# A change to a kernel

A Trainium2 kernel in raw Bass. Each change is traced through the code before it is run; then its result is given, and at the end why.

## The inputs

From the reference program:

~~~python
kernel_name = 'mk_adaln_d1_jaxref_r4_6be65d'
~~~

The reference program's inputs, by name, type and shape:

~~~text
L0_attn_x: float32 [2, 2048, 256]
L0_attn_Wq: float32 [256, 256]
L0_attn_Wk: float32 [256, 256]
L0_attn_Wv: float32 [256, 256]
L0_attn_Wo: float32 [256, 256]
L0_ffn_w1s: float32 [256, 1024]
L0_ffn_w2s: float32 [256, 1024]
L0_ffn_w3s: float32 [1024, 256]
L0_ffn_W1: float32 [8, 256, 1024]
L0_ffn_W2: float32 [8, 256, 1024]
L0_ffn_W3: float32 [8, 1024, 256]
L0_ffn_Wg: float32 [256, 8]
L0_c: float32 [2, 256]
L0_wmod: float32 [256, 1536]
~~~

## The kernel

This version passes the check below. Parts that the changes do not touch are left out, as marked.

~~~python
import concourse.bass as bass
from concourse import mybir
from contextlib import ExitStack
F32 = mybir.dt.float32
F32R = mybir.dt.float32r
BF16 = mybir.dt.bfloat16
F16 = mybir.dt.float16
I32 = mybir.dt.int32
U32 = mybir.dt.uint32
ALU = mybir.AluOpType
ACT = mybir.ActivationFunctionType
AX = mybir.AxisListType
ds = bass.ds
P = 128
B, S, D = 2, 2048, 256
T = B * S
# ... lines 17 to 21 left out
CHUNKS = T // P
TILE = 256
SUB = TILE // P
# ... lines 25 to 30 left out
RING = 3
# ... lines 32 to 36 left out
class OwnOrder:
    def __init__(self, eng, sem, passed=0):
        self.eng, self.sem, self.passed, self.n = eng, sem, passed, 0
    def __call__(self, ins):
        ins.then_inc(self.sem, 1)
        self.n += 1
    def wait(self):
        self.eng.wait_ge(self.sem, self.passed + self.n)
    def step(self, ins):
        self(ins)
        self.wait()
# ... lines 48 to 50 left out
    def sb(self, name, shape, dtype=F32):
        return self.stack.enter_context(self.nc.sbuf_tensor(name, shape, dtype))
    def ps(self, name, shape):
        return self.stack.enter_context(self.nc.psum_tensor(name, shape, F32))
    def sem(self, name):
        return self.stack.enter_context(self.nc.semaphore(name))
def rsqrt(nc, order, y, variance, v, t, g):
    n = y.shape[-1]
    order.step(nc.gpsimd.tensor_tensor(v, variance, g.eps[:, 0:n], ALU.add))
    order(nc.gpsimd.tensor_tensor(y, v, g.minus_half[:, 0:n], ALU.pow))
    order.step(nc.gpsimd.tensor_tensor(v, v, g.minus_half[:, 0:n], ALU.mult))
    for i in range(1):
        order.step(nc.gpsimd.tensor_tensor(t, y, y, ALU.mult))
        order.step(nc.gpsimd.tensor_tensor(t, t, v, ALU.mult))
        order.step(nc.gpsimd.tensor_tensor(t, t, g.three_halves[:, 0:n], ALU.add))
        last = nc.gpsimd.tensor_tensor(y, y, t, ALU.mult)
    return last
def apart(nc, g, cell=0):
    nc.vector.tensor_copy(g.scrap[:, cell:cell + 1], g.scrap[:, 1:2])
def setup(nc, g, dram):
    with ExitStack() as stack:
        t = Tensors(nc, stack)
        cond = t.sb("cond", [P, KD, B])
        cond_e = t.sb("cond_e", [P, KD, B])
        cond_silu = t.sb("cond_silu", [P, KD, B])
        cond_wide, wmod = g.cond_wide, g.wmod
        wqkv = t.sb("wqkv", [P, KD, 3 * D])
        zeros = g.zeros
        number = t.sb("number", [P, CHUNKS], I32)
        col_ps = t.ps("col_ps", [P, 512])
        cond_in, wmod_in, wq_in = (t.sem(n) for n in ("cond_in", "wmod_in", "wq_in"))
        act_done, col_done = (t.sem(n) for n in ("s_act_done", "s_col_done"))
        silu_done, dve_own, pool_own, zeroed = (
            t.sem(n) for n in ("silu_done", "s_dve_own", "s_pool_own", "zeroed"))
        pad_out = g.pad_out
        with nc.Block() as block:
            @block.sync
            def _(sp):
# ... lines 89 to 100 left out
                sp.dma_start(dram["qk"].rearrange("a f t -> (a f) t")[:, 0:P].rearrange("(m p) t -> p m t", p=P),
                             zeros[:, 0:1, 0:P].broadcast_to([P, 8, P])).then_inc(pad_out, 16)
# ... lines 103 to 107 left out
            def _(pool):
                order = OwnOrder(pool, pool_own)
# ... lines 110 to 113 left out
                order.step(nc.gpsimd.iota(number[:], pattern=[[P, CHUNKS]], base=0, channel_multiplier=1))
                order(nc.gpsimd.tensor_copy(g.x[:, :, D], number[:]))
                for b in range(B):
                    order(nc.gpsimd.memset(g.x[:, b * CHUNKS // B:(b + 1) * CHUNKS // B, D + 1:XROW], float(b)))
# ... lines 118 to 120 left out
                order(nc.gpsimd.memset(g.scrap[:], 0.0))
# ... lines 122 to 151 left out
            def _(dve):
                order = OwnOrder(dve, dve_own)
                dve.wait_ge(act_done, 1)
                order.step(nc.vector.tensor_scalar(cond_e[:], cond_e[:], 1.0, None, ALU.add))
                order.step(nc.vector.reciprocal(cond_e[:], cond_e[:]))
                order.step(nc.vector.tensor_tensor(cond_silu[:], cond[:], cond_e[:], ALU.mult))
                nc.vector.tensor_copy(
                    cond_wide[:], cond_silu[:].unsqueeze(3).broadcast_to([P, KD, B, P])).then_inc(silu_done, 1)
                dve.wait_ge(col_done, 1)
                cols = col_ps[:, 0:2 * KD * B].rearrange("p (s m b) -> p s m b", s=2, m=KD)
                order(nc.vector.tensor_copy(g.shift_a[:], cols[:, 0].rearrange("p m b -> p b m")))
                order(nc.vector.tensor_scalar(g.scale_a[:], cols[:, 1].rearrange("p m b -> p b m"),
                                              1.0, None, ALU.add))
                dve.wait_ge(act_done, 3)
                order(nc.vector.scalar_tensor_tensor(
                    g.wqkv_lo[:, :, 0:D], wqkv[:, :, 0:D], HD ** -0.5, g.wqkv_hi[:, :, 0:D].bitcast(F32),
                    ALU.mult, ALU.subtract))
                order(nc.vector.tensor_tensor(g.wqkv_lo[:, :, D:3 * D], wqkv[:, :, D:3 * D],
                                              g.wqkv_hi[:, :, D:3 * D].bitcast(F32), ALU.subtract))
                order.wait()
            @block.tensor
            def _(pe):
                pe.wait_ge(silu_done, 1)
                pe.wait_ge(wmod_in, 16)
                for n in range(2 * KD):
                    for k in range(KD):
                        last = nc.tensor.matmul(col_ps[:, n * B:(n + 1) * B], wmod[:, k, n * P:(n + 1) * P],
                                                cond_silu[:, k, :], start=(k == 0), stop=(k == KD - 1))
                last.then_inc(col_done, 1)
def load_tokens(sp, g, dram, m, u):
    sp.dma_start(g.x[:, ds(m * SUB, SUB), 0:D],
                 dram["x"][ds(m * TILE, TILE), :].rearrange("(s p) d -> p s d", p=P)).then_inc(g.x_in[u], 16)
def project(nc, g, dram):
    with ExitStack() as stack:
        t = Tensors(nc, stack)
        xn = t.sb("xn", [P, 2, SUB, D])
# ... lines 188 to 193 left out
        mean_var = t.sb("mean_var", [P, 2, SUB, 2])
        newv = t.sb("newv", [P, 2, SUB])
        rstd = t.sb("rstd", [P, 2, SUB])
        newt = t.sb("newt", [P, 2, SUB])
# ... lines 198 to 201 left out
        names = ("var_ready", "rstd_ready", "xn_ready", "h_transposed", "hi_ready", "lo_ready",
                 "qk_done", "v_done", "qk_hi", "qk_split", "v_0", "v_1", "v_rest_ready", "v_split", "rows_done", "rows_used", "dve_own",
                 "pool_own")
# ... lines 205 to 214 left out
        with nc.Block() as block:
            @block.sync
            def _(sp):
# ... lines 218 to 220 left out
                def body(n, u, k, last):
# ... lines 222 to 225 left out
                    sp.dma_start(dram["qk"].rearrange("a (m p) t -> p (a m) t", p=P)[:, :, ds(n * TILE + P, TILE)],
                                 qk[:, u].rearrange("p a m t -> p (a m) t").bitcast(F32)).then_inc(qk_out[u], 16)
                    sp.wait_ge(s["v_split"], n + 3)
                    sp.dma_start(dram["v"][ds(n * TILE + P, TILE), :].rearrange("(s p) c -> p s c", p=P),
# ... lines 230 to 238 left out
            def _(pool):
# ... lines 240 to 247 left out
                def find_rstd(m, u, passed):
                    order = OwnOrder(pool, s["pool_own"], passed)
                    pool.wait_ge(s["var_ready"], m + 1)
                    rsqrt(nc, order, rstd[:, u], mean_var[:, u, :, 1], newv[:, u], newt[:, u],
                          g).then_inc(s["rstd_ready"], 1)
# ... lines 253 to 256 left out
                def body(n, u, k, last):
# ... lines 258 to 260 left out
                    for c in range(SUB):
                        last_ins = nc.gpsimd.tensor_tensor(
                            v_rows[:, u, c, :, 2 * HD:3 * HD], v_rest[:, c].rearrange("p (h d) -> p h d", h=H),
                            v_rows[:, u, c, :, HD:2 * HD], ALU.subtract)
# ... lines 265 to 267 left out
            def _(act):
                def evacuate_h(m, u, batch):
                    act.wait_ge(s["h_transposed"], m + 1)
                    for kd in range(KD):
                        sc = g.scale_a[:].rearrange("p b m -> p (b m)")[:, ds(batch * KD + kd, 1)]
                        sh = g.shift_a[:].rearrange("p b m -> p (b m)")[:, ds(batch * KD + kd, 1)]
# ... lines 274 to 276 left out
                for b in range(B):
                    act.wait_ge(s["rows_done"], b + 1)
                    nc.scalar.activation(g.gate_a[:, b, :], qk_ps[:, b, 0, 0:D], ACT.Copy)
                    nc.scalar.activation(g.shift_b[:, b, :], qk_ps[:, b, 0, D:2 * D], ACT.Copy)
                    nc.scalar.activation(g.scale_b[:, b, :], qk_ps[:, b, 1, 0:D], ACT.Copy, bias=1.0)
# ... lines 282 to 284 left out
                def body(n, u, k, last):
                    if inside(last, 1):
                        evacuate_h(n + 1, 1 - u, (n + 1) // (STEPS // B))
# ... lines 288 to 300 left out
            def _(dve):
                def take_stats(m, u, k, passed):
                    order = OwnOrder(dve, s["dve_own"], passed)
                    dve.wait_ge(x_in[u], 16 * (k + 1))
                    apart(nc, g)
                    for c in range(SUB):
                        order(nc.vector.bn_stats(stats[:, u, c], g.x[:, ds(m * SUB + c, 1), 0:D].rearrange("p a d -> p (a d)")))
                    order.wait()
                    apart(nc, g, cell=2)
                    for c in range(SUB):
                        last_ins = nc.vector.bn_aggr(mean_var[:, u, c], stats[:, u, c])
                    last_ins.then_inc(s["var_ready"], 1)
                    return order.n
                def normalise(m, u):
                    dve.wait_ge(s["rstd_ready"], m + 1)
                    for c in range(SUB):
                        last_ins = nc.vector.tensor_scalar(
                            xn[:, u, c], g.x[:, ds(m * SUB + c, 1), 0:D].rearrange("p a d -> p (a d)"),
                            mean_var[:, u, c, 0:1], rstd[:, u, c:c + 1], ALU.subtract, ALU.mult)
                    last_ins.then_inc(s["xn_ready"], 1)
                def rest_of_h(m, u):
                    dve.wait_ge(s["hi_ready"], m + 1)
                    nc.vector.tensor_tensor(h_lo[:, u], h_t[:, u], h_hi[:, u].bitcast(F32),
                                            ALU.subtract).then_inc(s["lo_ready"], 1)
                per = take_stats(0, 0, 0, 0)
                take_stats(1, 1, 0, per)
                normalise(0, 0)
                take_stats(2, 0, 1, 2 * per)
                normalise(1, 1)
                rest_of_h(0, 0)
                def body(n, u, k, last):
                    if inside(last, 1):
                        rest_of_h(n + 1, 1 - u)
                    if inside(last, 2):
                        dve.wait_ge(s["h_transposed"], n + 1)
                        normalise(n + 2, u)
# ... lines 337 to 339 left out
                    for half in range(2):
                        last_ins = nc.vector.tensor_tensor(
                            qk[:, u, 1, 2 * half:2 * half + 2].rearrange("p m t -> p (m t)"), qk_ps[:, u, half],
                            qk[:, u, 0, 2 * half:2 * half + 2].rearrange("p m t -> p (m t)").bitcast(F32), ALU.subtract)
# ... lines 344 to 346 left out
                    nc.vector.tensor_tensor(
                        v_rest[:].rearrange("p c (h d) -> p c h d", h=H),
                        v_ps[:, u].rearrange("p c (h d) -> p c h d", h=H), v_rows[:, u, :, :, 0:HD],
                        ALU.subtract).then_inc(s["v_rest_ready"], 1)
# ... lines 351 to 355 left out
            def _(pe):
                def transpose_h(m, u):
                    pe.wait_ge(s["xn_ready"], m + 1)
                    for kd in range(KD):
                        for c in range(SUB):
                            last_ins = nc.tensor.transpose(h_ps[:, kd, c * P:(c + 1) * P],
                                                           xn[:, u, c, kd * P:(kd + 1) * P], g.ident[:])
                    last_ins.then_inc(s["h_transposed"], 1)
                pe.wait_ge(g.wmod_rest_in, 16)
                for b in range(B):
# ... lines 366 to 373 left out
                pe.wait_ge(s["rows_used"], B)
# ... lines 375 to 401 left out
def load_chunk(sp, g, dram, c, r):
    for part in range(4):
        rows = slice(part * HD, (part + 1) * HD)
        q = dram["qk"][part // 2, 0:D, ds(c * P + P, P)].rearrange("(h d) t -> d h t", d=HD)
        k = dram["qk"][part % 2, D:2 * D, ds(c * P, 2 * P)].rearrange("(h d) t -> d h t", d=HD)
        sp.dma_start(g.q_stack[rows, r].bitcast(F32), q).then_inc(g.qkv_in[r], 16)
        sp.dma_start(g.k_stack[rows, r].bitcast(F32), k).then_inc(g.qkv_in[r], 16)
    sp.dma_start(g.v_win[:, r], dram["v"][ds(c * P, 2 * P), :].rearrange("(w p) n -> p w n", p=P)
                 ).then_inc(g.qkv_in[r], 16)
def attend(nc, g, dram):
    with ExitStack() as stack:
        t = Tensors(nc, stack)
        q_stack, k_stack, v_win, qkv_in = g.q_stack, g.k_stack, g.v_win, g.qkv_in
        sign, size = (g.raw[:, i * B * D:(i + 1) * B * D].rearrange("p (b d) -> p b d", b=B) for i in range(2))
        neg_max = t.sb("neg_max", [P, RING, 2])
        probs = t.sb("probs", [P, 2, 2, 2 * P])
        pt_hi = t.sb("pt_hi", [P, 2, 4, P], F16)
        pt_lo = t.sb("pt_lo", [P, 2, 4, P], F16)
        inverse = t.sb("inverse_sums", [P, 2, PAIRS])
        att_raw = t.sb("att_raw", [P, 2, PAIRS, HD])
        att = t.sb("att", [P, 2, PAIRS, HD])
        att_t = t.sb("att_t", [P, KD, P])
        gated = t.sb("gated", [P, D])
        stats = t.sb("stats2", [P, 6])
        mean_var = t.sb("mean_var2", [P, 2])
        newv = t.sb("newv2", [P, 1])
# ... lines 428 to 434 stand in the diff
        pt_ps = t.ps("pt_ps", [P, 2, 512])
        o_ps = t.ps("o_ps", [P, 2, 512])
        rows_ps = t.ps("rows_ps", [P, 512])
        h_out = [t.sem(f"h_out{r}") for r in range(RING)]
# ... lines 439 to 445 stand in the diff
            for c in range(2):
                body(c, c % RING, c // RING)
            with eng.Fori(0, (CHUNKS - 5) // RING) as k:
                for v in range(RING):
                    body(2 + v + RING * k, (2 + v) % RING, k + (2 + v) // RING)
            for c in range(CHUNKS - 3, CHUNKS + 2):
                body(c, c % RING, c // RING)
        def within(c, back=0, ahead=0):
            return not isinstance(c, int) or back <= c < CHUNKS + back - ahead
        def flat(a):
            return a.rearrange("p a d -> p (a d)")
        with nc.Block() as block:
            @block.sync
            def _(sp):
                for c in range(1, RING):
                    for u in range(2):
                        stores = 2 if c < RING - 1 else STEPS // 2 + 1
# ... lines 463 to 465 left out
                def pad(name, width, c):
                    rows = dram[name].rearrange("(a s p) d -> p a s d", p=P, s=SUB)
                    sp.dma_start(rows[:, :, c], g.zeros[:, c:c + 1, 0:width].broadcast_to(
                        [P, SORTED // TILE, width])).then_inc(zero_out, 16)
                def body(c, r, turn):
                    if within(c, back=2):
                        sp.wait_ge(s["h_ready"], c - 1)
                        sp.dma_start(dram["h_rows"][ds((c - 2) * P, P), :], h[:, (r + 1) % RING, :]
                                     ).then_inc(h_out[(r + 1) % RING], 16)
                    if within(c, ahead=RING):
                        sp.wait_ge(s["pv_done"], PAIRS * (c + 1) + 2)
                        load_chunk(sp, g, dram, c + RING, r)
                    if isinstance(c, int) and c < 2:
                        pad("h_sorted", D, c)
                    if isinstance(c, int) and CHUNKS - 3 <= c < CHUNKS - 1:
                        pad("x_sorted", XROW, c - (CHUNKS - 3))
                    if isinstance(c, int) and c == CHUNKS - 1:
                        load_weights(sp, g, dram["w1s"], dram["w2s"], dram["w3s"], g.shared_in)
                chunks(body, sp)
                for r in range(RING):
                    sp.wait_ge(h_out[r], 16 * ((CHUNKS - 1 - r) // RING + 2))
                sp.wait_ge(zero_out, 16 * 2 * SUB)
            @block.gpsimd
            def _(pool):
                for name, n in (("p_transposed", 2), ("pv_done", 2), ("o_used", 2), ("att_transposed", 1),
                                ("logits_used", 2)):
# ... lines 492 to 517 stand in the diff
                def exps(n, p, r):
                    act.wait_ge(s["max_ready"], n + 1)
                    act.wait_ge(s["p_transposed"], n + 1)
                    for i in range(2):
                        ins = nc.scalar.activation(probs[:, p % 2, i], s_ps[:, r, i * 2 * P:(i + 1) * 2 * P],
                                                   ACT.Exp, bias=neg_max[:, r, i:i + 1])
                    ins.then_inc(s["exp_done"], 1)
                exps(0, 0, 0)
                def body(c, r, turn):
                    for p in range(PAIRS):
                        n = PAIRS * c + p
                        if within(c, ahead=(p == PAIRS - 1)):
                            exps(n + 1, p + 1, (PAIRS * r + p + 1) % RING)
                        if p == 3 and within(c, back=1):
                            act.wait_ge(s["att_transposed"], c + 1)
                            nc.scalar.activation(att_t[:].rearrange("p k t -> p (k t)"), rows_ps[:, 0:D],
                                                 ACT.Copy).then_inc(s["att_t_ready"], 1)
                        if p == 6 and within(c, back=2):
                            act.wait_ge(s["h_transposed"], c - 1)
                            nc.scalar.activation(h_t[:].rearrange("p k t -> p (k t)"), rows_ps[:, 0:D],
                                                 ACT.Copy).then_inc(s["h_t_ready"], 1)
                        if within(c):
# ... lines 540 to 545 left out
            def _(dve):
# ... lines 547 to 550 left out
                def sum_parts(c, half):
                    dve.wait_ge(s["pv_done"], PAIRS * c + 4 * half + 4 + 2)
                    o = o_ps[:, half, 0:PAIRS * VROW].rearrange("p (h c) -> p h c", h=PAIRS)
                    nc.vector.tensor_reduce(
                        att_raw[:, half], o[:, :, 0:3 * HD].rearrange("p h (a d) -> p h d a", a=3), AX.X, ALU.add)
                    nc.vector.reciprocal(inverse[:, half], o[:, :, 3 * HD]).then_inc(s["o_used"], 1)
                def divide(c, half):
                    dve.wait_ge(s["o_used"], 2 * c + half + 1 + 2)
                    if half == 0:
                        dve.wait_ge(s["att_transposed"], c + 1)
                    nc.vector.tensor_tensor(
                        att[:, half], att_raw[:, half], inverse[:, half].unsqueeze(2).broadcast_to([P, PAIRS, HD]),
                        ALU.mult).then_inc(s["att_ready"], 1)
                def gate(c):
                    dve.wait_ge(s["projected"], c)
                    nc.vector.tensor_tensor(gated[:], rows_ps[:, D:2 * D],
                                            flat(g.gate_a[:, ds((c - 1) // (CHUNKS // B), 1), :]),
                                            ALU.mult).then_inc(s["gated_ready"], 1)
                def statistics(c):
                    dve.wait_ge(s["x_ready"], c)
                    apart(nc, g)
                    nc.vector.bn_stats(stats[:], flat(g.x[:, ds(c - 1, 1), 0:D])).then_inc(s["stats_ready"], 1)
                def variance(c):
# ... lines 574 to 583 stand in the diff
                                          ).then_inc(s["logits_used"], 1)
                order = OwnOrder(dve, gates_own)
                for gate_rows in (g.gate_a, g.gate_b):
                    order.step(nc.vector.tensor_scalar(sign[:], gate_rows[:], 0.0, 2.0, ALU.is_ge, ALU.mult))
                    order.step(nc.vector.tensor_scalar(sign[:], sign[:], 1.0, None, ALU.subtract))
                    order.step(nc.vector.tensor_tensor(size[:], gate_rows[:], sign[:], ALU.mult))
                    order.step(nc.vector.tensor_scalar(size[:], size[:], 0.25, None, ALU.max))
                    order.step(nc.vector.tensor_tensor(gate_rows[:], size[:], sign[:], ALU.mult))
                order(nc.vector.tensor_tensor(g.gate_step[:], g.gate_b[:, 1, :], g.gate_b[:, 0, :], ALU.subtract))
                row_max(0, 0)
                row_max(1, 1)
                def body(c, r, turn):
                    for p in range(PAIRS):
                        n = PAIRS * c + p
                        if within(c, ahead=(p >= PAIRS - 2)):
                            row_max(n + 2, (PAIRS * r + p + 2) % RING)
                        if within(c):
                            dve.wait_ge(s["hi_done"], n + 1)
                            nc.vector.tensor_tensor(pt_lo[:, p % 2].rearrange("p a t -> p (a t)"), pt_ps[:, p % 2],
                                                    pt_hi[:, p % 2].rearrange("p a t -> p (a t)"),
                                                    ALU.subtract).then_inc(s["lo_done"], 1)
                        if p == 0 and within(c, back=1):
# ... lines 606 to 613 stand in the diff
                            statistics(c)
                        if p == 6 and within(c):
                            sum_parts(c, 0)
                        if p == 6 and within(c, back=1):
                            variance(c)
                        if p == 7 and within(c):
                            divide(c, 0)
                        if p == 7 and within(c, back=2):
                            keep_logits(c)
                chunks(body, dve)
            @block.tensor
            def _(pe):
                def which_mask(c):
                    per = CHUNKS // B
                    which = (c + per - 1) // per - c // per
                    return which if isinstance(which, int) else pe.snap(pe.to_reg(which), min_val=0, max_val=1)
                def scores(n, p, r, turn, mask, guard=True):
                    bank = (PAIRS * r + p) % RING
                    if p == 0:
                        pe.wait_ge(qkv_in[r], 16 * LOADS * (turn + 1))
                    if guard:
                        pe.wait_ge(s["exp_done"], n - 2)
                    nc.tensor.matmul(s_ps[:, bank], g.identb[:], flat(g.mask[:, ds(mask, 1), :]),
# ... lines 637 to 674 left out
                for p in range(RING):
                    scores(p, p, 0, 0, mask, guard=False)
                transpose_probs(0, 0)
                def body(c, r, turn):
                    mask = which_mask(c) if within(c) else None
                    for p in range(PAIRS):
                        n = PAIRS * c + p
                        q = p + RING
                        if p == 4 and within(c, back=1):
                            pe.wait_ge(s["att_t_ready"], c)
                            multiply_rows(att_t, g.wo, D, "projected")
                        if p == 7 and within(c, back=2):
                            pe.wait_ge(s["h_t_ready"], c - 1)
                            multiply_rows(h_t, g.wg, E, "logits_done")
                        if q < PAIRS:
                            if within(c):
                                scores(n + RING, q, r, turn, mask)
                        elif within(c, ahead=1):
                            if q == PAIRS:
                                mask = which_mask(c + 1)
                            scores(n + RING, q - PAIRS, (r + 1) % RING, turn + (r + 1) // RING, mask)
                        if within(c, ahead=(p == PAIRS - 1)):
                            transpose_probs(n + 1, p + 1)
                        if p == 2 and within(c, back=1):
                            pe.wait_ge(s["att_ready"], 2 * c)
                            pe.wait_ge(s["logits_used"], c)
                            transpose_rows(att[:].rearrange("p a h d -> p (a h d)"), "att_transposed")
                        if p == 5 and within(c, back=2):
                            pe.wait_ge(s["h_ready"], c - 1)
                            if within(c, back=1):
                                pe.wait_ge(s["gated_ready"], c)
                            transpose_rows(h[:, (r + 1) % RING], "h_transposed")
                        if within(c):
                            weigh(c, n, p, r)
                chunks(body, pe)
def route(nc, g, dram):
    with ExitStack() as stack:
        t = Tensors(nc, stack)
        less_eight = t.sb("less_eight", [P, E])
        top = t.sb("top", [P, CHUNKS])
        onehot = t.sb("onehot", [P, CHUNKS, E])
        held = t.sb("held", [P, CHUNKS, E])
        counts = t.sb("counts", [P, CHUNKS, E])
        sums = t.sb("count_sums", [P, 2, CHUNKS, E])
        whole = t.sb("whole", [P, E], I32)
        tiles = t.sb("tiles", [P, E])
        tile_sums = t.sb("tile_sums", [P, 2, E])
        bounds = t.sb("bounds_f", [P, E + 1])
        rank_ps = t.ps("rank_ps", [P, 512])
# ... lines 724 to 726 left out
        with nc.Block() as block:
# ... lines 728 to 737 left out
            def _(pool):
# ... lines 739 to 746 left out
                for i in range(1, 3):
                    pool.wait_ge(hi_done, i + 1)
                    cols = slice(i * KD * F, (i + 1) * KD * F)
                    nc.gpsimd.tensor_tensor(g.w_lo[:, 0, cols], g.raw[:, cols], g.w_hi[:, 0, cols].bitcast(F32),
                                            ALU.subtract).then_inc(lo_done, 1)
                pool.wait_ge(lo_done, 2)
            @block.vector
            def _(dve):
                order = OwnOrder(dve, own)
                wide = [P, CHUNKS, E]
                order.step(nc.vector.tensor_reduce(top[:], g.logits[:], AX.X, ALU.max))
                order.step(nc.vector.tensor_tensor(onehot[:], g.logits[:], top[:].unsqueeze(2).broadcast_to(wide),
                                                   ALU.is_ge))
                dve.wait_ge(eight_ready, 1)
                experts = less_eight[:].unsqueeze(1).broadcast_to(wide)
                order.step(nc.vector.tensor_tensor(held[:], onehot[:], experts, ALU.mult))
                order.step(nc.vector.tensor_reduce(top[:], held[:], AX.X, ALU.min))
                nc.vector.tensor_tensor(onehot[:], experts, top[:].unsqueeze(2).broadcast_to(wide),
                                        ALU.is_equal).then_inc(chosen, 1)
                dve.wait_ge(hi_done, 1)
                order(nc.vector.tensor_tensor(g.w_lo[:, 0, 0:KD * F], g.raw[:, 0:KD * F],
                                              g.w_hi[:, 0, 0:KD * F].bitcast(F32), ALU.subtract))
                dve.wait_ge(ranked, 1)
                flat = lambda a: a.rearrange("p c e -> p (c e)")
                order(nc.vector.tensor_copy(flat(counts[:]), count_ps[:, 0:CHUNKS * E]))
                order.step(nc.vector.tensor_copy(flat(sums[:, 0]), count_ps[:, 0:CHUNKS * E]))
                now, d = 0, 1
                while d < CHUNKS:
                    order(nc.vector.tensor_tensor(sums[:, 1 - now, d:], sums[:, now, d:], sums[:, now, :CHUNKS - d],
                                                  ALU.add))
                    order.step(nc.vector.tensor_copy(sums[:, 1 - now, :d], sums[:, now, :d]))
                    now, d = 1 - now, 2 * d
                order.step(nc.vector.tensor_scalar(tiles[:], sums[:, now, CHUNKS - 1], float(TILE - 1), None, ALU.add))
# ... lines 780 to 786 left out
                while d < E:
                    order(nc.vector.tensor_tensor(tile_sums[:, 1 - at, d:], tile_sums[:, at, d:],
                                                  tile_sums[:, at, :E - d], ALU.add))
# ... lines 790 to 792 left out
                order(nc.vector.tensor_scalar(bounds[:, 1:], tile_sums[:, at], float(STEPS), None, ALU.add))
                order.step(nc.vector.tensor_tensor(tiles[:], tile_sums[:, at], tiles[:], ALU.subtract))
                order(nc.vector.tensor_copy(g.bounds[:], bounds[:]))
                order(nc.vector.tensor_scalar(tiles[:], tiles[:], float(TILE), None, ALU.mult))
                order.step(nc.vector.tensor_tensor(sums[:, now], sums[:, now], counts[:], ALU.subtract))
                order.step(nc.vector.tensor_tensor(sums[:, now], sums[:, now],
                                                   rank_ps[:, 0:CHUNKS * E].rearrange("p (c e) -> p c e", e=E), ALU.add))
                order.step(nc.vector.tensor_tensor(sums[:, now], sums[:, now],
                                                   tiles[:].unsqueeze(1).broadcast_to(wide), ALU.add))
                order.step(nc.vector.tensor_tensor(sums[:, now], sums[:, now], onehot[:], ALU.mult))
                order.step(nc.vector.tensor_reduce(top[:], sums[:, now], AX.X, ALU.add))
                order.step(nc.vector.tensor_copy(g.slots[:], top[:]))
            @block.tensor
            def _(pe):
                pe.wait_ge(chosen, 1)
                pe.wait_ge(eight_ready, 2)
                flat = onehot[:].rearrange("p c e -> p (c e)")
                nc.tensor.matmul(rank_ps[:, 0:CHUNKS * E], g.before[:], flat, start=True, stop=True)
                nc.tensor.matmul(count_ps[:, 0:CHUNKS * E], g.ones[:], flat, start=True, stop=True).then_inc(ranked, 1)
def load_rows(sp, g, dram, source, at):
    sp.dma_start(g.rows[:], dram[source][ds(at, TILE), :].rearrange("(s p) d -> p s d", p=P)
# ... lines 814 to 821 left out
def experts(nc, g, dram):
    with ExitStack() as stack:
# ... lines 824 to 839 left out
        names = ("scattered", "index_h_ready", "index_x_ready", "h_transposed", "h_hi_ready", "h_ready", "gu_done", "gelu_done",
                 "mul_done", "a_hi_done", "a_ready", "y_done", "x_ready", "y_used", "x_rows_out", "x_rows_free", "x_in", "gates_ready", "raw_in",
# ... lines 842 to 844 left out
        def tiles(eng, body, before=None):
# ... lines 846 to 849 left out
            def expert(e, slot, more):
                first = eng.value_load(g.bounds[0:1, ds(e, 1)], min_val=STEPS, max_val=STEPS + TILES_MAX - 1)
                end = eng.value_load(g.bounds[0:1, ds(e + 1, 1)], min_val=STEPS + 1, max_val=STEPS + TILES_MAX)
                if before:
                    before(e)
                body(first, slot, e + 1 if more else None, True, False)
                with eng.If(end > first + 1):
                    with eng.Fori(first + 1, end) as i:
                        body(i, slot, None, True, False)
# ... lines 859 to 863 left out
        def load_next_weights(pool, e):
            load_weights(pool, g, *(dram[n][ds(e, 1)].rearrange("a k n -> (a k) n") for n in ("W1", "W2", "W3")),
                         s["raw_in"])
        with nc.Block() as block:
            @block.sync
            def _(sp):
                def body(i, slot, nxt, routed, last):
# ... lines 871 to 874 left out
                    sp.wait_ge(s["h_transposed"], i + 1)
                    if not routed:
                        sp.wait_ge(s["scattered"], scattered)
                    load_rows(sp, g, dram, "h_sorted" if routed or last else "h_rows", at)
                    if routed:
                        sp.wait_ge(s["x_rows_free"], i)
                        sp.dma_start(x_rows[:], dram["x_sorted"][ds(x_at, TILE), :].rearrange(
                            "(s p) d -> p s d", p=P)).then_inc(s["x_in"], 16)
                tiles(sp, body)
                end = sp.value_load(g.bounds[0:1, E:E + 1], min_val=STEPS + E, max_val=STEPS + TILES_MAX)
                rows_all = sp.snap(sp.to_reg(16 * (end + 1)))
                sp.wait_ge(s["x_rows_free"], end)
                sp.wait_ge(s["rows_in"], rows_all)
                sp.sem_inc(s["all_stored"], 1)
            @block.gpsimd
            def _(pool):
                pool.sem_inc(s["mul_done"], 4)
                pool.sem_inc(s["y_used"], 1)
                pool.sem_inc(s["x_in"], 16 * STEPS)
                pool.sem_inc(s["gates_ready"], STEPS)
                load_next_weights(pool, 0)
                def apart_on_pool(cell):
                    return nc.gpsimd.tensor_tensor(g.scrap[:, cell:cell + 1], g.scrap[:, 1:2], g.scrap[:, 1:2], ALU.add)
                def scatter(name, index, rows, done):
                    for c in range(SUB):
                        nc.gpsimd.indirect_dma_start(
                            out=dram[name][:, :],
                            out_offset=bass.IndirectOffsetOnAxis(ap=index[:, c:c + 1], axis=0),
                            in_=rows[:, c, :], in_offset=None).then_inc(s[done], 16)
                def scatter_h(i):
                    if not (isinstance(i, int) and i == 0):
                        pool.wait_ge(s["scattered"], SUB * 16 * i)
                    pool.wait_ge(s["rows_in"], 16 * (i + 1))
                    apart_on_pool(2)
                    nc.gpsimd.tensor_copy(index_h[:], g.slots[:, ds(i * SUB, SUB)]).then_inc(s["index_h_ready"], 1)
                    pool.wait_ge(s["index_h_ready"], i + 1)
                    apart_on_pool(3)
                    scatter("h_sorted", index_h, rows, "scattered")
                def body(i, slot, nxt, routed, last):
                    if not routed and not last:
                        scatter_h(i + 1)
                    if nxt is not None:
                        for p in range(PIECES):
                            pool.wait_ge(s["hi_split"], PIECES * nxt + p + 1)
                            cols = slice(p * PIECE, (p + 1) * PIECE)
                            ins = nc.gpsimd.tensor_tensor(g.w_lo[:, 1 - slot, cols], g.raw[:, cols],
                                                          g.w_hi[:, 1 - slot, cols].bitcast(F32), ALU.subtract)
                        ins.then_inc(s["lo_split"], 1)
                    if not (isinstance(i, int) and i == 0):
                        pool.wait_ge(s["x_rows_free"], i)
                    pool.wait_ge(s["x_ready"], i + 1)
                    apart_on_pool(5)
                    where = x_rows[:, :, D] if routed else g.slots[:, ds(i * SUB, SUB)]
                    nc.gpsimd.tensor_copy(index_x[:], where).then_inc(s["index_x_ready"], 1)
                    pool.wait_ge(s["index_x_ready"], i + 1)
                    apart_on_pool(6)
                    if routed:
                        scatter("out", index_x, x_rows[:, :, 0:D], "x_rows_out")
                    else:
                        scatter("x_sorted", index_x, x_rows, "x_rows_out")
                    pool.wait_ge(s["x_rows_out"], SUB * 16 * (i + 1))
                    apart_on_pool(7).then_inc(s["x_rows_free"], 1)
                    if nxt is not None and (not isinstance(nxt, int) or nxt + 1 < E):
                        pool.wait_ge(s["lo_split"], nxt + 1)
                        apart_on_pool(4)
                        load_next_weights(pool, nxt + 1)
                scatter_h(0)
                tiles(pool, body)
            @block.scalar
            def _(act):
                def evacuate_h(i):
                    act.wait_ge(s["h_transposed"], i + 1)
                    nc.scalar.activation(h_hi[:], h_ps[:], ACT.Copy).then_inc(s["h_hi_ready"], 1)
                def body(i, slot, nxt, routed, last):
                    for j in range(KF):
                        act.wait_ge(s["gu_done"], KF * i + j + 1)
                        act.wait_ge(s["mul_done"], KF * i + j - 1 + 4)
                        nc.scalar.activation(gelu[:, j % 2], gu_ps[:, j % 4, 0:TILE], ACT.Gelu).then_inc(s["gelu_done"], 1)
                        if nxt is not None:
                            if j == 0:
                                act.wait_ge(s["raw_in"], 48 * (nxt + 1))
                            cols = slice(j * PIECE, (j + 1) * PIECE)
                            nc.scalar.activation(g.w_hi[:, 1 - slot, cols], g.raw[:, cols],
# ... lines 958 to 962 left out
            def _(dve):
                def rest_of_h(i):
                    dve.wait_ge(s["h_hi_ready"], i + 1)
                    nc.vector.tensor_tensor(h_lo[:], h_ps[:], h_hi[:].bitcast(F32), ALU.subtract).then_inc(s["h_ready"], 1)
                def body(i, slot, nxt, routed, last):
                    def low(j):
                        dve.wait_ge(s["a_hi_done"], KF * i + j + 1)
                        nc.vector.tensor_tensor(a_lo[:, j], a[:, j % 3], a_hi[:, j].bitcast(F32),
                                                ALU.subtract).then_inc(s["a_ready"], 1)
                    for j in range(KF):
                        dve.wait_ge(s["gelu_done"], KF * i + j + 1)
                        nc.vector.tensor_tensor(a[:, j % 3], gelu[:, j % 2], gu_ps[:, j % 4, TILE:2 * TILE],
                                                ALU.mult).then_inc(s["mul_done"], 1)
# ... lines 976 to 981 left out
                    if routed:
                        dve.wait_ge(s["x_in"], 16 * (i + 1))
                        for c in range(SUB):
                            ins = nc.vector.scalar_tensor_tensor(
                                gates[:, c], g.gate_step[:], x_rows[:, c, D + 1:XROW], g.gate_b[:, 0, :],
                                ALU.mult, ALU.add)
# ... lines 988 to 990 left out
                    else:
                        shared_gate = g.gate_b[:, ds(i // (STEPS // B), 1), :].rearrange("p a d -> p (a d)")
                        gate = lambda c: shared_gate
                    dve.wait_ge(s["y_done"], i + 1)
                    for c in range(SUB):
                        ins = nc.vector.tensor_tensor(gated[:, c, 0:D], y_ps[:, c, 0:D], gate(c), ALU.mult)
                    ins.then_inc(s["y_used"], 1)
                    dve.wait_ge(s["y_used"], i + 2)
                    if not routed and not (isinstance(i, int) and i == 0):
                        dve.wait_ge(s["x_rows_free"], i)
                    x, n = (x_rows[:], D) if routed else (g.x[:, ds(i * SUB, SUB), :], XROW)
                    nc.vector.tensor_tensor(x_rows[:, :, 0:n], x[:, :, 0:n], gated[:, :, 0:n],
                                            ALU.add).then_inc(s["x_ready"], 1)
# ... lines 1004 to 1008 left out
            def _(pe):
                def transpose_h(i):
# ... lines 1011 to 1015 left out
                    ins.then_inc(s["h_transposed"], 1)
                def weights(slot, which, k, cols, n):
                    at = which * KD * F + k * n
                    cols = slice(at + cols.start, at + cols.stop)
                    return g.w_hi[:, slot, cols], g.w_lo[:, slot, cols]
                def body(i, slot, nxt, routed, last):
                    for j in range(KF):
                        if j == 0:
                            pe.wait_ge(s["h_ready"], i + 1)
                        pe.wait_ge(s["mul_done"], KF * i + j + 1)
                        cols = slice(j * P, (j + 1) * P)
                        for which in range(2):
                            products(nc, gu_ps[:, j % 4, which * TILE:(which + 1) * TILE],
                                     [(*weights(slot, which, kd, cols, F), h_hi[:, kd], h_lo[:, kd])
# ... lines 1030 to 1032 left out
                    for k in range(KF):
                        pe.wait_ge(s["a_ready"], KF * i + k + 1)
                        w_hi, w_lo = weights(slot, 2, k, slice(0, D), D)
# ... lines 1036 to 1044 left out
class Globals:
    def __init__(self, t):
        self.x = t.sb("x_res", [P, CHUNKS, XROW])
# ... lines 1048 to 1052 left out
        self.logits = t.sb("logits", [P, CHUNKS, E])
        self.scrap = t.sb("scrap", [P, 8])
        self.gate_b = t.sb("gate_b", [P, B, D])
# ... lines 1056 to 1058 left out
    def for_attention(self, t):
# ... lines 1060 to 1063 left out
        self.cond_wide = self.raw[:, KD * 6 * D:KD * (6 * D + B * P)].rearrange("p (k b n) -> p k b n", k=KD, b=B)
# ... lines 1065 to 1070 left out
        self.q_stack = t.sb("q_stack", [4 * HD, RING, H, P], F32R)
        self.k_stack = t.sb("k_stack", [4 * HD, RING, H, 2 * P], F32R)
        self.v_win = t.sb("v_win", [P, RING, 2, H * VROW], BF16)
        self.qkv_in = [t.sem(f"qkv_in{r}") for r in range(RING)]
# ... lines 1075 to 1078 left out
        self.shift_a = t.sb("shift_a", [P, B, KD])
        self.scale_a = t.sb("scale_a", [P, B, KD])
        self.gate_a = t.sb("gate_a", [P, B, D])
        self.shift_b = t.sb("shift_b", [P, B, D])
        self.scale_b = t.sb("scale_b", [P, B, D])
    def for_experts(self, t):
        self.slots = t.sb("slots", [P, CHUNKS], U32)
# ... lines 1086 to 1090 left out
        self.before = t.sb("before", [P, P])
# ... lines 1092 to 1112 left out
def kernel(**inputs):
# ... lines 1114 to 1130 left out
    return r.results[0]["out_0_dram"][0:T].reshape(B, S, D)
~~~

## The check

Each version is built for the chip and then run in the instruction-level simulator with its race detector on. The run must end, and the outputs must be finite and agree with the reference within bounds. A version can fail by a data race, a semaphore race, a deadlock, NaN or inf, wrong values, a read of memory that it has not written, or a refusal by the build. The simulator fills memory that was never written with NaN and refuses most reads of bytes that still belong to an earlier tile.

## Change 1, to the kernel above

~~~diff
--- before.py
+++ after.py
@@ -428,7 +428,6 @@
         rstd = t.sb("rstd2", [P, 1])
         newt = t.sb("newt2", [P, 1])
         xn = t.sb("xn2", [P, D])
-        h_mul = t.sb("h_mul", [P, D])
         h = t.sb("h2", [P, RING, D])
         h_t = t.sb("h2_t", [P, KD, P])
         s_ps = t.ps("s_ps", [P, RING, 512])
@@ -439,7 +438,7 @@
         zero_out, gates_own = t.sem("zero_out"), t.sem("gates_own")
         names = ("scored", "max_ready", "exp_done", "p_transposed", "hi_done", "lo_done", "pv_done", "o_used",
                  "att_ready", "att_transposed", "att_t_ready", "projected", "gated_ready", "x_ready", "var_ready",
-                 "rstd_ready", "xn_ready", "h_ready", "h_transposed", "h_t_ready", "logits_done",
+                 "h_ready", "h_transposed", "h_t_ready", "logits_done",
                  "logits_used", "stats_ready", "pool_own")
         s = {n: t.sem("a_" + n) for n in names}
         def chunks(body, eng):
@@ -492,26 +491,26 @@
                     pool.sem_inc(s[name], n)
                 for r in range(RING):
                     pool.sem_inc(h_out[r], 16)
-                ROOT = 6
-                OWN = ROOT + 1
+                OWN = 10
                 def body(c, r, turn):
-                    if within(c, back=2):
-                        order = OwnOrder(pool, s["pool_own"], OWN * (c - 2) + ROOT)
-                        slot, its_turn = (r + 1) % RING, turn - (r < 2)
-                        batch = (c - 2) // (CHUNKS // B)
-                        pool.wait_ge(s["xn_ready"], c - 1)
-                        order.step(nc.gpsimd.tensor_tensor(h_mul[:], xn[:], flat(g.scale_b[:, ds(batch, 1), :]),
-                                                           ALU.mult))
-                        pool.wait_ge(h_out[slot], 16 * (its_turn + 1))
-                        nc.gpsimd.tensor_tensor(h[:, slot], h_mul[:], flat(g.shift_b[:, ds(batch, 1), :]),
-                                                ALU.add).then_inc(s["h_ready"], 1)
                     if within(c, back=1):
                         x = flat(g.x[:, ds(c - 1, 1), 0:D])
+                        batch = (c - 1) // (CHUNKS // B)
+                        slot, its_turn = (r + 2) % RING, turn - (r < 1)
                         pool.wait_ge(s["gated_ready"], c)
                         nc.gpsimd.tensor_tensor(x, x, gated[:], ALU.add).then_inc(s["x_ready"], 1)
                         order = OwnOrder(pool, s["pool_own"], OWN * (c - 1))
                         pool.wait_ge(s["var_ready"], c)
-                        rsqrt(nc, order, rstd[:], mean_var[:, 1:2], newv[:], newt[:], g).then_inc(s["rstd_ready"], 1)
+                        order.step(rsqrt(nc, order, rstd[:], mean_var[:, 1:2], newv[:], newt[:], g))
+                        order.step(nc.gpsimd.tensor_tensor(xn[:], x, mean_var[:, 0:1].broadcast_to([P, D]),
+                                                           ALU.subtract))
+                        order.step(nc.gpsimd.tensor_tensor(xn[:], xn[:], rstd[:].broadcast_to([P, D]), ALU.mult))
+                        order.step(nc.gpsimd.tensor_tensor(xn[:], xn[:], flat(g.scale_b[:, ds(batch, 1), :]),
+                                                           ALU.mult))
+                        pool.wait_ge(h_out[slot], 16 * (its_turn + 1))
+                        nc.gpsimd.tensor_tensor(h[:, slot], xn[:], flat(g.shift_b[:, ds(batch, 1), :]),
+                                                ALU.add).then_inc(s["h_ready"], 1)
+                        assert order.n == OWN
                 chunks(body, pool)
             @block.scalar
             def _(act):
@@ -574,10 +573,6 @@
                     dve.wait_ge(s["stats_ready"], c)
                     apart(nc, g, cell=2)
                     nc.vector.bn_aggr(mean_var[:], stats[:]).then_inc(s["var_ready"], 1)
-                def normalise(c):
-                    dve.wait_ge(s["rstd_ready"], c - 1)
-                    nc.vector.tensor_scalar(xn[:], flat(g.x[:, ds(c - 2, 1), 0:D]), mean_var[:, 0:1], rstd[:, 0:1],
-                                            ALU.subtract, ALU.mult).then_inc(s["xn_ready"], 1)
                 def keep_logits(c):
                     dve.wait_ge(s["logits_done"], c - 1)
                     nc.vector.tensor_copy(flat(g.logits[:, ds(c - 2, 1), :]), rows_ps[:, D:D + E]
@@ -606,8 +601,6 @@
                             sum_parts(c - 1, 1)
                         if p == 1 and within(c, back=1):
                             divide(c - 1, 1)
-                        if p == 2 and within(c, back=2):
-                            normalise(c)
                         if p == 4 and within(c, back=1):
                             gate(c)
                         if p == 5 and within(c, back=1):
~~~

### Trace

1. The hunks in order:
   - Hunk 1 drops the SBUF buffer `h_mul` (1 KiB per partition).
   - Hunk 2 drops the semaphores `rstd_ready` and `xn_ready`.
   - Hunk 3 rewrites the pool body. `OWN` becomes 10, and the whole normalisation of chunk c-1 runs in body c with `slot = (r + 2) % RING` and `its_turn = turn - (r < 1)`. It touches `xn`, `rstd`, `mean_var`, `h`, `h_out` and `h_ready`.
   - Hunk 4 removes `normalise` on the vector queue, with its wait on `rstd_ready` and its `xn_ready` increment.
   - Hunk 5 removes the call `normalise(c)` at p == 2.

2. Count of `pool_own`. In `rsqrt`, `order.step` and `order` count add 1, pow 2, mult 3, and the loop's three steps 4, 5, 6. The returned `last` is counted by the caller as 7, then subtract 8, times `rstd` 9, times `scale_b` 10. The assert meets 10, and the base `OWN * (c - 1)` is 0 for c=1, 10 for c=2 and 310 for c=32. The count is consistent.

3. Slots and turns. Chunk m = c-1. For c=1, r=1, turn 0: slot 0, its_turn 0, wait 16, which is the pre-increment. For c=3, r=0, turn 1: slot 2, its_turn 0, which is chunk 2. For c=4, r=1, turn 1: slot 0, its_turn 1, wait 32, so chunk 0 must be stored. For c=32, r=2, turn 10: slot 1, its_turn 10, chunk 31, since 31 = 3·10+1. Sync in body c stores `h[:, (r + 1) % RING]`, chunk c-2, after `h_ready` reaches c-1; these agree.

4. Operands. `mean_var[:, 0:1].broadcast_to([P, D])` and `rstd[:].broadcast_to([P, D])` are SBUF reads with a zero step; nothing on Pool touches PSUM. `scale_b` and `shift_b` were written in `project`. `batch = (c - 1) // 16` is the batch of chunk c-1. The formula stays (x-mean)·rstd·scale+shift. Values hold.

5. Can `bn_aggr` of c+1 overwrite `mean_var` while Pool still reads it? Pool waits on `pool_own` after the subtract, and only in body c+1 issues the add that increments `x_ready`. `dve.wait_ge(s["x_ready"], c)` in `statistics` (with c+1) precedes `variance(c+1)`. That chain orders it.

6. Does Pool read its own `x` too early? `x_ready`, then `stats_ready`, then `var_ready` sit between the add and the subtract. For `xn`, every read-after-write has a `step`. The final add into `h` reads `xn` with no wait of its own before the next body's subtract, but several completed steps of Pool, each waited for, lie between. No fault there.

7. Old readers of the `h` slot. PE transposed chunk m-3 in its body m-1. Pool's write of chunk m in body m+1 follows `gated_ready` m+1, which follows `projected` from PE body m+1. The Trainium skill's TensorE page states that matmuls complete in program order, so the transpose is over.

8. Deadlock? `h_ready` c-1 now comes from pool body c-1, earlier than before. Pool body c-1 needs `var_ready` c-1 (vector body c-1, p 6) and the store of chunk c-5 (sync body c-3). Neither needs PE's p 5 in body c. No cycle appears.

9. The removed block carried an indirect order. Formerly `h_ready` c-1 followed `xn_ready` c-1, issued by the vector queue in body c at p 2, hence after `keep_logits(c-1)` at p 7 of body c-1. The new `h_ready` c-1 follows only `variance(c-1)`, at p 6 of body c-1, before `keep_logits(c-1)`. Does PE have another wait protecting `rows_ps`, which `keep_logits` reads at `rows_ps[:, D:D + E]`?

10. Middle trip, c=10. At p 2 PE runs `pe.wait_ge(s["logits_used"], c)`. `logits_used` starts at 2, and `keep_logits(2)` to `keep_logits(9)` bring it to 10, so `keep_logits(9)` is done before the transpose at p 5. That line covers c up to 32.

11. Last trip, c=33. `within(33, back=1)` asks 33 < 33 and is false, so the p 2 block, both of its waits, the p 4 block and the inner `gated_ready` wait are skipped. `within(33, back=2)` is true. PE therefore goes from body 32, p 7 (`multiply_rows(h_t, g.wg, E, "logits_done")` for chunk 30) to `pe.wait_ge(s["h_ready"], 32)`, then `transpose_rows(h..., "h_transposed")`, whose result ACT reads at `rows_ps[:, 0:D]`.

12. Follow the other side. `keep_logits(32)` waits `logits_done` 31 and copies `rows_ps[:, D:D + E]` out. `h_ready` 32 comes from pool body 32, whose inputs are `gated_ready` 32, `var_ready` 32 and `h_out`. None lies after `keep_logits(32)`, the vector queue having issued `variance(32)` before it. So the PE write of the transpose and the vector read of the logits, in the one 2 KiB bank `rows_ps [P, 512]`, are unordered. The Trainium skill's PSUM page says that two engines on the same bank and quadrant collide even on disjoint columns.

13. It goes further at p 7 of body 33. PE waits `h_t_ready` 32, which ACT raises after `h_transposed`, with no vector work on the path. `multiply_rows(h_t, g.wg, E, ...)` then rewrites the very columns `keep_logits(32)` may still read. The bodies of `transpose_rows` and `multiply_rows` are among left-out lines; no printed wait on `logits_used` covers c=33.

14. Could an earlier fault preempt it? Values, counts and space hold by steps 2 to 6, and body 33 is late in `attend`. In time, Pool's chain of dependent operations probably ends after the short copy, but that is likelihood, not an order.

15. Forecast: the build should go through and the steady-state trips should be sound. In the drain body c=33 the removed `normalise(33)` took away the only printed order between `keep_logits(32)` reading `rows_ps` and PE's next writes to that bank. A race detector should report a data race there; a pass remains possible only if a hidden wait closes it or if detection depends on actual overlap.

Verdict before the run: it fails with a data race (chance of passing: 17 in 100).

### Result

The version failed with a data race.

~~~text
PsumBankConflict: PSUM bank conflict (core 0): PE WRITE(rows_ps) and the earlier DVE READ(rows_ps) both use PSUM bank 7, partitions 0-31, and nothing orders them: the earlier instruction is DVE instruction #1122 and engine PE is only synchronized with DVE instructions through #1121.
Prior Instruction I-2824 : DVE TensorCopy wait:S[a_logits_done]>=31 out=[dt.float32@logits_set+240:[[256, 128], [1, 8]]] in=[dt.float32@rows_ps_set+256:[[512, 128], [1, 8]]]  update:S[a_logits_used]++1
Current Instruction I-4289 :  PE Matmult wait:S[a_h_ready]>=32 out=[dt.float32@rows_ps_set:[[512, 128], [1, 128]]] in=[dt.float32@ident_set:[[128, 128], [1, 128]], dt.float32@h2_set+256:[[768, 128], [1, 128]]] start_tensor_calc=True stop_tensor_calc=True is_transpose=True tile_size=(128, 128) tile_position=(0, 0) 
~~~

## Trying a fix

Step 12 found it: I-4289 is PE's transpose behind `a_h_ready` >= 32, and I-2824, DVE #1122, is `keep_logits(32)`; PE is synchronized only through #1121, `variance(32)`. PE needs `logits_used` >= 33 before p 5 writes `rows_ps`, which also covers step 13.

~~~diff
--- before.py
+++ after.py
@@ -695,4 +695,5 @@
                         if p == 5 and within(c, back=2):
                             pe.wait_ge(s["h_ready"], c - 1)
+                            pe.wait_ge(s["logits_used"], c)
                             if within(c, back=1):
                                 pe.wait_ge(s["gated_ready"], c)
~~~

`logits_used` starts at 2, and `keep_logits(2)` to `keep_logits(32)` add 31, so the wait for 33 in body 33 covers the reported read. Earlier bodies already wait for the same count at p 2. There is no cycle: `keep_logits(32)` needs `logits_done` 31 from PE body 32. The p 7 write comes later on PE and is covered too. What remains is a fault this one hid after body 33, which looks unlikely. Chance of passing: 93 in 100.

The patched version passed the check.

The run confirms that the one added wait lets the version pass; the patched version was not run on a chip. It cures the fault: body 33's transpose now needs the count that the logits copy itself completes. In bodies 2 to 32 the wait repeats the one at p 2, so an `else` to the inner `if within(c, back=1):` would also do. It gives up nothing of the change, only the unsafe overlap in body 33.

## Why change 1 failed

The rule is in the message and in the Trainium skill's PSUM page: PE and DVE must not meet in one bank and quadrant, even at disjoint columns. By that page, when the two accesses overlap in time the hardware raises a `PSUM_COLLISION` error and the colliding read mostly returns wrong data; how often they would overlap here was not run.

Before the change, Pool's wait for `xn_ready` 32 protected these lines: `normalise(33)` raised it from behind the logits copy on the vector queue.

The trace in hindsight. Steps 9 to 12 decided it: the order lost with the removed `normalise`, the `logits_used` wait that covers c up to 32, and its absence at c=33. The counts of steps 2 and 10 hold on recount.

The result settles step 15's doubt about detection: the message names the missing order, whatever the likely timing of step 14. It also settles that the unprinted `transpose_rows` writes `rows_ps` with no covering wait.

Step 13's second conflict, `multiply_rows` over the logits columns, rested on left-out lines and is not in the message. The patched version orders it too, because its p 5 wait comes earlier on PE.

To carry over. When a stage moves to another engine, list what the removed block's place in its queue ordered for third parties, and check the drain trips, where guards such as `within(c, back=1)` switch off the waits that cover the steady state.
